# A change to a kernel

A Trainium2 kernel in Tile for eight cores. Each change is traced through the code before it is run; then its result is given, and at the end why.

## The inputs

From the reference program:

~~~python
kernel_name = 'mk_flamingo_gated_d1_seqx_r2_dc914b'
~~~

The reference program's inputs, by name, type and shape, before any split over the cores:

~~~text
x: bfloat16 [4, 2048, 512]
ctx_768: bfloat16 [4, 154, 384]
g_xattn: bfloat16 [1]
g_ffn: bfloat16 [1]
L0_xattn_Wq: bfloat16 [512, 1024]
L0_xattn_Wk: bfloat16 [384, 1024]
L0_xattn_Wv: bfloat16 [384, 1024]
L0_xattn_Wo: bfloat16 [1024, 512]
L0_xattn_bo: bfloat16 [512]
L0_ffn_router_w: bfloat16 [512, 8]
L0_ffn_w1: bfloat16 [8, 512, 2048]
L0_ffn_w2: bfloat16 [8, 2048, 512]
~~~

## The kernel

This version passes the check below.

~~~python
from contextlib import ExitStack
from concourse import mybir, bass
ALU = mybir.AluOpType
ACT = mybir.ActivationFunctionType
AX = mybir.AxisListType
ENG = mybir.EngineType
BF = mybir.dt.bfloat16
F32 = mybir.dt.float32
I32 = mybir.dt.int32
PSUM = bass.MemoryType.PSUM
NT = 8
D = 512
H = 16
KEYS = 154
REM = KEYS - 128
TE = 4
RW = 516
GROUPS = [list(range(8))]
REACH = 60.0
def input_shard_spec():
    eight = ("core_a", "core_b", "hbm")
    return {
        "x": (("core_a", "core_b"), "hbm", None),
        "ctx_768": (("core_a", "core_b"), None, None),
        "L0_ffn_w1": (eight, None, None),
        "L0_ffn_w2": (eight, None, None),
    }
def kernel(tc, ins, outs):
    with tc.manual_schedule():
        _body(tc, ins, outs)
def _body(tc, ins, outs):
    nc = tc.nc
    x = ins["x"][:].rearrange("b s d -> (b s) d")
    ctx = ins["ctx_768"][:].rearrange("b s d -> (b s) d")
    wq, wk, wv, wo = (ins["L0_xattn_W" + c][:] for c in "qkvo")
    bo = ins["L0_xattn_bo"][:]
    rw = ins["L0_ffn_router_w"][:]
    w1 = ins["L0_ffn_w1"][:].rearrange("e d f -> (e d) f")
    w2 = ins["L0_ffn_w2"][:].rearrange("e f d -> (e f) d")
    out = outs[0][:].rearrange("b s d -> (b s) d")
    ag = nc.dram_tensor("ag_rows", [NT * 8 * 128, RW], BF)
    agt = ag[:].rearrange("(t r p) d -> p r t d", t=NT, r=8)
    es = ExitStack()
    const = es.enter_context(tc.tile_pool(name="const", bufs=1))
    work = es.enter_context(tc.tile_pool(name="work", bufs=2))
    early_cm = tc.tile_pool(name="early", bufs=1)
    early = early_cm.__enter__()
    pick_e = const.tile([128, 8, TE], BF, name="pick_e")
    pick_l = const.tile([128, 8, NT - TE], BF, name="pick_l")
    xt = early.tile([128, NT, D], BF, name="xt")
    ctx_s = early.tile([128, 2, 384], BF, name="ctx_s")
    wk_s = early.tile([128, 3, 1024], BF, name="wk_s")
    wq_s = early.tile([128, 4, 1024], BF, name="wq_s")
    wv_s = early.tile([128, 3, 1024], BF, name="wv_s")
    gx = early.tile([128, 2], BF, name="gx")
    bo_s = early.tile([128, D], BF, name="bo_s")
    rw_s = early.tile([128, 4, 8], BF, name="rw_s")
    wo_s = const.tile([128, 8, D], BF, name="wo_s")
    w1_s = const.tile([128, 4, 2048], BF, name="w1_s")
    w2_s = const.tile([128, 16, D], BF, name="w2_s")
    xv = x.rearrange("(t p) d -> p t d", p=128)
    wqv = wq.rearrange("(k p) n -> p k n", p=128)
    pid = nc.vector.partition_id()
    nc.scalar.preload_act_table_set("natural_log_exp_and_others")
    diff = early.tile([128, 128], BF, name="diff")
    nc.gpsimd.iota(diff[:], pattern=[[1, 128]], base=0, channel_multiplier=-1,
                   allow_small_or_imprecise_dtypes=True)
    nc.sync.dma_start(out=ctx_s[:, 0], in_=ctx[0:128])
    nc.scalar.dma_start(out=xt[:, 0:2], in_=xv[:, 0:2])
    nc.sync.dma_start(out=ctx_s[0:REM, 1], in_=ctx[128:KEYS])
    nc.sync.dma_start(out=xt[:, 2:4], in_=xv[:, 2:4])
    nc.sync.dma_start(out=wq_s[:, :, 0:512], in_=wqv[:, :, 0:512])
    nc.sync.dma_start(out=wk_s[:], in_=wk.rearrange("(k p) n -> p k n", p=128))
    nc.sync.dma_start(out=wq_s[:, :, 512:1024], in_=wqv[:, :, 512:1024])
    nc.sync.dma_start(out=xt[:, 4:8], in_=xv[:, 4:8])
    nc.sync.dma_start(out=wv_s[:], in_=wv.rearrange("(k p) n -> p k n", p=128))
    nc.sync.dma_start(out=wo_s[:], in_=wo.rearrange("(k p) n -> p k n", p=128))
    nc.sync.dma_start(out=w1_s[:], in_=w1.rearrange("(k p) f -> p k f", p=128))
    nc.sync.dma_start(out=w2_s[:], in_=w2.rearrange("(k p) d -> p k d", p=128))
    eps = const.tile([128, 1], F32, name="eps")
    nc.gpsimd.memset(eps[:], 1e-5)
    ident = const.tile([128, 128], BF, name="ident")
    nc.vector.tensor_scalar(ident[:], diff[:], 0.0, None, ALU.is_equal)
    kr = const.tile([128, 8, 64], BF, name="kr")
    nc.gpsimd.memset(kr[:], 0.0)
    nc.gpsimd.dma_start(out=gx[:, 0:1], in_=ins["g_xattn"][:].rearrange("(o f) -> o f", o=1).to_broadcast([128, 1]))
    nc.gpsimd.dma_start(out=gx[:, 1:2], in_=ins["g_ffn"][:].rearrange("(o f) -> o f", o=1).to_broadcast([128, 1]))
    nc.gpsimd.dma_start(out=bo_s[:], in_=bo.rearrange("(o d) -> o d", o=1).to_broadcast([128, D]))
    nc.gpsimd.dma_start(out=rw_s[:], in_=rw.rearrange("(k p) e -> p k e", p=128))
    ones = const.tile([128, 128], BF, name="ones")
    nc.gpsimd.memset(ones[:], 1.0)
    vr = const.tile([128, 4, 4, 65], BF, name="vr")
    nc.gpsimd.memset(vr[:], 0.0)
    for j in range(4):
        nc.gpsimd.memset(vr[32 * j:32 * j + REM, :, j, 64:65], 1.0)
    vm = const.tile([128, H, 65], BF, name="vm")
    nc.gpsimd.memset(vm[:, :, 64:65], 1.0)
    halves = early.tile([128, 2], BF, name="halves")
    nc.gpsimd.memset(halves[:], 0.0)
    nc.gpsimd.memset(halves[0:64, 0:1], 1.0)
    nc.gpsimd.memset(halves[64:128, 1:2], 1.0)
    big = early.tile([128, 2], BF, name="big")
    nc.gpsimd.memset(big[:], 0.0)
    nmt = const.tile([128, NT * 128], BF, name="nmt")
    nc.gpsimd.memset(nmt[:], 0.0)
    bo_t = early.tile([128, D], F32, name="bo_t")
    ht = early.tile([128, 4, NT * 128], BF, name="ht")
    xb = const.tile([128, NT, D], F32, name="xb")
    qt = const.tile([128, 8, NT * 128], BF, name="qt")
    kt = const.tile([128, 8, KEYS], BF, name="kt")
    ctxt = early.tile([128, 3, KEYS], BF, name="ctxt")
    x1 = [const.tile([128, D], BF, name=f"x1_{t}") for t in range(NT)]
    auxb = const.tile([128, NT, 4], BF, name="auxb")
    pick = const.tile([128, NT], BF, name="pick")
    mk_e = const.tile([128, 8, NT], BF, name="mk_e")
    nc.gpsimd.memset(mk_e[:], 0.0)
    es1 = ExitStack()
    cc = es1.enter_context(tc.collective(replica_groups=GROUPS, shared_outs=[ag[:], pick_e[:], pick_l[:]], sems=4))
    s_pick, s_row = (cc.sems[0], cc.sems[1]), (cc.sems[2], cc.sems[3])
    def rstd_of(mv, rstd, tag):
        n = mv.shape[1]
        ln = work.tile([128, n, 1], F32, name="ln", tag="ln" + tag)
        nc.scalar.activation(ln[:], mv[:, :, 1:2], ACT.Ln, bias=eps[:])
        nc.scalar.activation(rstd, ln[:], ACT.Exp, scale=-0.5)
    def moments(src, mv, tag):
        st = work.tile([128, 6], F32, name="st", tag="st" + tag, bufs=4)
        nc.vector.bn_stats(st[:], src)
        nc.vector.bn_aggr(mv, st[:])
    psa = ExitStack()
    ps1 = psa.enter_context(tc.tile_pool(name="ps_one", bufs=2, space=PSUM))
    pss = psa.enter_context(tc.tile_pool(name="ps_s", bufs=2, space=PSUM))
    pst = psa.enter_context(tc.tile_pool(name="ps_st", bufs=2, space=PSUM))
    mv1 = early.tile([128, NT, 2], F32, name="mv1")
    rs1 = early.tile([128, NT, 1], F32, name="rs1")
    hbs = {}
    def norm_stats(t0, between=lambda: None):
        moments(xt[:, t0], mv1[:, t0], "a")
        between()
        moments(xt[:, t0 + 1], mv1[:, t0 + 1], "a")
        rstd_of(mv1[:, t0:t0 + 2], rs1[:, t0:t0 + 2], "a")
    def norm_apply(t):
        hb = early.tile([128, D], BF, name="hb", bufs=4)
        nc.vector.tensor_scalar(hb[:], xt[:, t], mv1[:, t, 0:1], rs1[:, t], ALU.subtract, ALU.mult)
        hbs[t] = hb
    def norm_turn(t, copy=nc.vector.tensor_copy):
        tp = ps1.tile([128, 4, 128], BF, name="tp", tag="one")
        for k in range(4):
            nc.tensor.transpose(tp[:, k], hbs[t][:, k * 128:(k + 1) * 128], ident[:])
        copy(ht[:, :, t * 128:(t + 1) * 128], tp[:])
    def queries(ch, m, copy):
        qp = (pss.tile([128, D], F32, name="qp", tag="sp") if m % 2 else
              ps1.tile([128, D], F32, name="qp", tag="one"))
        for k in range(4):
            nc.tensor.matmul(qp[:], lhsT=wq_s[:, k, m * 128:(m + 1) * 128],
                             rhs=ht[:, k, ch * 512:(ch + 1) * 512], start=(k == 0), stop=(k == 3))
        copy(qt[:, m, ch * 512:(ch + 1) * 512], qp[:])
    def keys(m0, n):
        kp = pst.tile([128, n, KEYS], F32, name="kp", tag="st")
        for m in range(m0, m0 + n):
            for k in range(3):
                nc.tensor.matmul(kp[:, m - m0], lhsT=wk_s[:, k, m * 128:(m + 1) * 128], rhs=ctxt[:, k],
                                 start=(k == 0), stop=(k == 2))
        nc.scalar.copy(kt[:, m0:m0 + n], kp[:])
        nc.gpsimd.tensor_copy(kr[0:64, m0:m0 + n, 0:REM], kt[0:64, m0:m0 + n, 128:KEYS])
        nc.gpsimd.tensor_copy(kr[64:128, m0:m0 + n, 32:32 + REM], kt[64:128, m0:m0 + n, 128:KEYS])
    def vals(c, copy):
        vp = pst.tile([128, 2, D], F32, name="vp", tag="st")
        for k in range(3):
            nc.tensor.matmul(vp[:, 0], lhsT=ctxt[:, k, 0:128], rhs=wv_s[:, k, c * 512:(c + 1) * 512],
                             start=(k == 0), stop=(k == 2))
        for k in range(3):
            for j in range(4):
                nc.tensor.matmul(vp[32 * j:32 * j + REM, 1], lhsT=ctxt[:, k, 128:KEYS],
                                 rhs=wv_s[:, k, c * 512:(c + 1) * 512], start=(k == 0), stop=(k == 2),
                                 tile_position=(0, 32 * j))
        nc.scalar.copy(vm[:, 8 * c:8 * c + 8, 0:64], vp[:, 0].rearrange("p (h d) -> p h d", d=64))
        for j in range(4):
            copy(
                vr[32 * j:32 * j + REM, 2 * c:2 * c + 2, j, 0:64],
                vp[32 * j:32 * j + REM, 1].rearrange("p (g j d) -> p g j d", g=2, j=4)[:, :, j])
    gs = early.tile([128, 8, 128], BF, name="gs")
    nc.gpsimd.memset(gs[:], 0.0)
    ku = early.tile([128, 8, KEYS], BF, name="ku")
    def gram():
        gp = pst.tile([128, 8, 128], F32, name="gram", tag="st")
        for m in range(8):
            for k in range(4):
                w = wq_s[:, k, m * 128:(m + 1) * 128]
                nc.tensor.matmul(gp[:, m], lhsT=w, rhs=w, start=(k == 0), stop=(k == 3))
        for b in range(2):
            r = slice(64 * b, 64 * b + 64)
            nc.scalar.copy(gs[r, :, r], gp[r, :, r])
    def gram_keys(m0, n):
        up = pst.tile([128, n, KEYS], F32, name="up", tag="st")
        for m in range(m0, m0 + n):
            nc.tensor.matmul(up[:, m - m0], lhsT=gs[:, m], rhs=kt[:, m], start=True, stop=True)
        nc.vector.tensor_tensor(ku[:, m0:m0 + n], up[:], kt[:, m0:m0 + n], ALU.mult)
    lens = []
    def lengths(m0, n):
        if m0 == 0:
            lens.append(pss.tile([128, 2, 8, 2], F32, name="sq", tag="sp"))
        sq = lens[0]
        for m in range(m0, m0 + n):
            nc.tensor.matmul(sq[:, 0, m], lhsT=ku[:, m, 0:128], rhs=halves[:], start=True, stop=True)
            nc.tensor.matmul(sq[0:REM, 1, m], lhsT=ku[:, m, 128:KEYS], rhs=halves[:], start=True, stop=True)
        if m0 + n == 8:
            nc.vector.tensor_reduce(big[:, 0:1], sq[:, 0].rearrange("p m b -> p (m b)"), AX.X, ALU.max)
            nc.vector.tensor_reduce(big[0:REM, 1:2], sq[0:REM, 1].rearrange("p m b -> p (m b)"), AX.X, ALU.max)
    wide = const.tile([1, 1], I32, name="wide")
    def compare():
        bt = pss.tile([1, 2, 128], BF, name="bt", tag="sp")
        for i in range(2):
            nc.tensor.transpose(bt[:, i], big[:, i:i + 1], ident[:])
        top = early.tile([1, 1], F32, name="top")
        nc.vector.tensor_reduce(top[:], bt[:].rearrange("o i p -> o (i p)"), AX.X, ALU.max)
        nc.vector.tensor_single_scalar(wide[:], top[:], (REACH * 8.0) ** 2 / D, op=ALU.is_ge)
    def warm(n):
        wp = pss.tile([128, D], F32, name="warm", tag="sp")
        for _ in range(n):
            nc.tensor.matmul(wp[:, 0:384], lhsT=ident[:], rhs=ctx_s[:, 0], start=True, stop=True)
    norm_stats(0)
    for k in range(3):
        cp = ps1.tile([128, KEYS], BF, name="cp", tag="one")
        nc.tensor.transpose(cp[:, 0:128], ctx_s[:, 0, k * 128:(k + 1) * 128], ident[:])
        nc.tensor.transpose(cp[:, 128:KEYS], ctx_s[0:REM, 1, k * 128:(k + 1) * 128], ident[0:REM, 0:REM])
        nc.scalar.copy(ctxt[:, k], cp[:])
    warm(5)
    def apply_first():
        norm_apply(0)
        norm_apply(1)
    norm_stats(2, apply_first)
    norm_apply(2)
    norm_apply(3)
    norm_turn(0, nc.scalar.copy)
    norm_turn(1, nc.scalar.copy)
    warm(5)
    norm_turn(2, nc.scalar.copy)
    norm_turn(3)
    slot_f = const.tile([128, 768], F32, name="slot_f")
    slot_b = const.tile([64, 256], BF, name="slot_b")
    slotp = const.tile([128, NT], F32, name="slotp")
    erev = const.tile([128, 4, 8], F32, name="erev")
    nc.gpsimd.iota(slot_f[:], pattern=[[1, 768]], base=0, channel_multiplier=0,
                   allow_small_or_imprecise_dtypes=True)
    nc.gpsimd.iota(slot_b[:], pattern=[[1, 256]], base=0, channel_multiplier=0,
                   allow_small_or_imprecise_dtypes=True)
    nc.gpsimd.iota(slotp[:], pattern=[[128, NT]], base=0, channel_multiplier=1,
                   allow_small_or_imprecise_dtypes=True)
    nc.gpsimd.iota(erev[:], pattern=[[0, 4], [-1, 8]], base=8, channel_multiplier=0,
                   allow_small_or_imprecise_dtypes=True)
    ci = const.tile([128, 4], I32, name="ci")
    nc.gpsimd.iota(ci[:, 0:1], pattern=[[0, 1]], base=0, channel_multiplier=1)
    sel_m = const.tile([128, 8, 128], BF, name="sel_m")
    nc.gpsimd.tensor_scalar(
        sel_m[0:64], ident[0:64, 0:16:2].unsqueeze(2).to_broadcast([64, 8, 128]), -1.0, None, ALU.mult)
    nc.gpsimd.tensor_scalar(
        sel_m[64:128], ident[64:128, 65:80:2].unsqueeze(2).to_broadcast([64, 8, 128]), -1.0, None, ALU.mult)
    sel_r = const.tile([128, 8, 2, 32], BF, name="sel_r")
    nc.gpsimd.memset(sel_r[:], 0.0)
    nc.gpsimd.tensor_scalar(
        sel_r[0:64, :, :, 0:REM],
        ident[0:64, 0:16].rearrange("p (a b) -> p a b", b=2).unsqueeze(3).to_broadcast([64, 8, 2, REM]),
        -1.0, None, ALU.mult)
    nm = const.tile([128, 128], BF, name="nm")
    def row_max(t):
        tsl = slice(t * 128, (t + 1) * 128)
        nc.vector.memset(nm[:], 0.0)
        for h0, n in ((0, 6), (6, 6), (12, 4)):
            sp = pst.tile([128, 2, 512], F32, name="sp", tag="st")
            for i in range(n):
                h = h0 + i
                b, j = i % 2, i // 2
                r = 64 * (h % 2)
                nc.tensor.matmul(sp[:, b, j * KEYS:(j + 1) * KEYS], lhsT=qt[r:r + 64, h // 2, tsl],
                                 rhs=kt[r:r + 64, h // 2], start=True, stop=True)
            nc.vector.tensor_reduce(
                nm[:, h0:h0 + n].rearrange("p (j b) -> p b j", b=2),
                sp[:, :, 0:(n // 2) * KEYS].rearrange("p b (j s) -> p b j s", s=KEYS),
                AX.X, ALU.max)
        nc.vector.tensor_copy(nm[:, 64:80], nm[:, 0:16])
        np_ = ps1.tile([128, 128], BF, name="np_", tag="one")
        nc.tensor.transpose(np_[:], nm[:], ident[:])
        nc.vector.tensor_copy(nmt[:, tsl], np_[:])
    def guard(ch):
        with tc.If(flag > 0):
            for t in range(4 * ch, 4 * ch + 4):
                row_max(t)
            for j in range(8):
                probs(ch, j, True)
            for gg in range(2):
                probs_rem(ch, gg, True)
    pt = [[None] * 8, [None] * 8]
    pr = [[None] * 2, [None] * 2]
    pools = {}
    def probs(ch, j, less_max=False):
        csl = slice(ch * 512, (ch + 1) * 512)
        sp = pst.tile([128, 2, 512], F32, name="stp", tag="st")
        for b in range(2):
            r = 64 * b
            nc.tensor.matmul(sp[:, b], lhsT=kt[r:r + 64, j, 0:128], rhs=qt[r:r + 64, j, csl],
                             start=True, stop=not less_max)
        for b in range(2):
            r = 64 * b
            if less_max:
                nc.tensor.matmul(sp[:, b], lhsT=sel_m[r:r + 64, j], rhs=nmt[r:r + 64, csl],
                                 start=False, stop=True)
        if not less_max:
            pt[ch][j] = pools["att"].tile([128, 2, 512], BF, name="pt", bufs=16)
        nc.scalar.activation(pt[ch][j][:], sp[:], ACT.Exp, scale=0.125)
    def probs_rem(ch, gg, less_max=False):
        csl = slice(ch * 512, (ch + 1) * 512)
        sp = pst.tile([128, 2, 512], F32, name="srp", tag="st")
        for i in range(2):
            for b in range(2):
                pair = 2 * (2 * gg + i) + b
                nc.tensor.matmul(sp[64 * b:64 * b + 64, i], lhsT=kr[:, pair], rhs=qt[:, pair, csl],
                                 start=True, stop=not less_max)
            for b in range(2):
                pair = 2 * (2 * gg + i) + b
                if less_max:
                    nc.tensor.matmul(sp[64 * b:64 * b + 64, i], lhsT=sel_r[:, pair].rearrange("p a b -> p (a b)"),
                                     rhs=nmt[:, csl], start=False, stop=True)
        if not less_max:
            pr[ch][gg] = pools["att"].tile([128, 2, 512], BF, name="pr", bufs=4)
        nc.scalar.activation(pr[ch][gg][:], sp[:], ACT.Exp, scale=0.125)
    o_sb, ots, x1ts, sts = {}, {}, {}, {}
    def values(t, pool, tag, g0, n):
        ch = t // 4
        lsl = slice((t % 4) * 128, (t % 4 + 1) * 128)
        if g0 == 0:
            o_sb[t] = pools["att"].tile([128, H, 64], BF, name="o_s", bufs=2)
        av = pool.tile([128, n, 512], F32, name="av", tag=tag)
        for i in range(n):
            g = g0 + i
            nc.tensor.matmul(av[:, i, 0:260], lhsT=pr[ch][g // 2][:, g % 2, lsl],
                             rhs=vr[:, g].rearrange("p j d -> p (j d)"), start=True, stop=False,
                             skip_group_check=True)
            for jj in range(4):
                h = 4 * g + jj
                nc.tensor.matmul(av[:, i, jj * 65:(jj + 1) * 65], lhsT=pt[ch][h // 2][:, h % 2, lsl],
                                 rhs=vm[:, h], start=False, stop=(jj == 3), skip_group_check=True)
        avv = av[:, :, 0:260].rearrange("p i (j d) -> p i j d", d=65)
        rec = work.tile([128, n, 4, 1], F32, name="rec")
        nc.vector.reciprocal(rec[:], avv[:, :, :, 64:65])
        nc.vector.tensor_tensor(
            o_sb[t][:, 4 * g0:4 * g0 + 4 * n].rearrange("p (i j) d -> p i j d", i=n), avv[:, :, :, 0:64],
            rec[:].to_broadcast([128, n, 4, 64]), ALU.mult)
    def turn(t, op_, first=lambda: None):
        for m in range(8):
            nc.tensor.transpose(op_[:, m], o_sb[t][:, 2 * m:2 * m + 2].rearrange("p h d -> p (h d)"), ident[:])
        first()
        ot = pools["att"].tile([128, 8, 128], BF, name="ot", bufs=2)
        nc.scalar.copy(ot[:], op_[:])
        ots[t] = ot
    def project(t, hook=lambda m: None):
        wp = ps1.tile([128, D], F32, name="wp", tag="one")
        for m in range(8):
            nc.tensor.matmul(wp[:], lhsT=ots[t][:, m], rhs=wo_s[:, m], start=(m == 0), stop=(m == 7))
            hook(m)
        nc.vector.scalar_tensor_tensor(x1[t][:], wp[:], tg[:, 0:1], xb[:, t], ALU.mult, ALU.add)
    row_inc = [0, 0]
    def send_row(t):
        row_inc[t >= TE] += cc.remote_dma_broadcast_einops(
            agt[:, :, t, 0:D], x1[t][:], remote_sem=s_row[t >= TE], repeat="R p f -> S p R f")
    def spread(t):
        moments(x1[t][:], mv2[:, t], "b")
    def scale(t):
        rstd_of(mv2[:, t:t + 1], aux[:, t:t + 1, 2:3], "b")
    mv2 = const.tile([128, NT, 2], F32, name="mv2")
    aux = const.tile([128, NT, 4], F32, name="aux")
    lg = const.tile([128, NT, 8], F32, name="lg")
    nc.gpsimd.memset(auxb[:], 0.0)
    def turn_x1(t, xp):
        for k in range(4):
            nc.tensor.transpose(xp[:, k], x1[t][:, k * 128:(k + 1) * 128], ident[:])
        x1t = pools["att"].tile([128, 4, 128], BF, name="x1t", bufs=2)
        nc.scalar.copy(x1t[:], xp[:])
        x1ts[t] = x1t
    def route(t):
        lp = ps1.tile([128, 8], F32, name="lp", tag="one")
        for q in range(8):
            nc.tensor.matmul(lp[:], lhsT=x1ts[t][:, q % 4], rhs=rwh[:, q // 4, q % 4],
                             start=(q == 0), stop=(q == 7))
        nc.vector.tensor_scalar(lg[:, t], lp[:], aux[:, t, 2:3], None, ALU.mult)
    def choose(t0, n, pick_in, sem):
        ts = slice(t0, t0 + n)
        lm = work.tile([128, n, 1], F32, name="lm")
        nc.vector.tensor_reduce(lm[:], lg[:, ts], AX.X, ALU.max)
        ld = work.tile([128, n, 8], F32, name="ld")
        nc.vector.tensor_tensor(ld[:], lg[:, ts], lm[:].to_broadcast([128, n, 8]), ALU.subtract)
        eq = work.tile([128, n, 8], F32, name="eq")
        nc.vector.scalar_tensor_tensor(eq[:], ld[:], 0.0, erev[:, 0:n], ALU.is_ge, ALU.mult)
        nc.vector.tensor_reduce(pick[:, ts].unsqueeze(2), eq[:], AX.X, ALU.max)
        ex = work.tile([128, n, 8], F32, name="ex")
        nc.scalar.activation(ex[:], ld[:], ACT.Exp)
        inc = cc.remote_dma_broadcast_einops(
            pick_in[:], pick[:, ts], remote_sem=sem, repeat="R p f -> S p R f")
        sm = work.tile([128, n, 1], F32, name="sm")
        nc.vector.tensor_reduce(sm[:], ex[:], AX.X, ALU.add)
        nc.vector.reciprocal(sm[:], sm[:])
        nc.vector.tensor_copy(auxb[:, ts, 1:2], mv2[:, ts, 0:1])
        nc.vector.tensor_copy(auxb[:, ts, 2:3], aux[:, ts, 2:3])
        nc.vector.tensor_scalar(auxb[:, ts, 0:1], sm[:], tg[:, 1:2], None, ALU.mult)
        return inc
    def send_aux(t0, n):
        row_inc[t0 >= TE] += cc.remote_dma_broadcast_einops(
            agt[:, :, t0:t0 + n, D:RW], auxb[:, t0:t0 + n], remote_sem=s_row[t0 >= TE],
            repeat="R p t f -> S p R t f")
    tg = const.tile([128, 2], F32, name="tg")
    att_cm = tc.tile_pool(name="att", bufs=2, side="right")
    pools["att"] = att_cm.__enter__()
    def small_consts():
        nc.vector.tensor_scalar(tg[:], gx[:], 30.0, None, ALU.min)
        nc.scalar.activation(tg[:], tg[:], ACT.Exp, scale=2.0)
        yield
        nc.vector.tensor_scalar(tg[:], tg[:], 1.0, None, ALU.add)
        nc.vector.reciprocal(tg[:], tg[:])
        nc.vector.tensor_scalar(tg[:], tg[:], -2.0, 1.0, ALU.mult, ALU.add)
        nc.vector.tensor_scalar(bo_t[:], bo_s[:], tg[:, 0:1], None, ALU.mult)
        for t in range(NT):
            nc.gpsimd.tensor_tensor(xb[:, t], xt[:, t], bo_t[:], ALU.add)
        yield
        rm = pss.tile([128, 8], F32, name="rm", tag="sp")
        for k in range(4):
            nc.tensor.matmul(rm[:], lhsT=ones[:], rhs=rw_s[:, k], start=(k == 0), stop=(k == 3))
        rmean = work.tile([128, 8], F32, name="rmean", bufs=1)
        nc.vector.tensor_scalar(rmean[:], rm[:], 1.0 / D, None, ALU.mult)
        rwc = work.tile([128, 4, 8], F32, name="rwc", bufs=1)
        nc.vector.tensor_tensor(rwc[:], rw_s[:], rmean[:].unsqueeze(1).to_broadcast([128, 4, 8]), ALU.subtract)
        nc.vector.tensor_copy(rwh[:, 0], rwc[:])
        nc.vector.tensor_tensor(rwh[:, 1], rwc[:], rwh[:, 0], ALU.subtract)
        yield
        nc.vector.tensor_scalar(uinc[:], diff[:], 0.0, None, ALU.is_ge)
        nc.vector.tensor_scalar(uexc[:], diff[:], 0.0, None, ALU.is_gt)
        yield
        nc.vector.tensor_scalar(sup[:], diff[:], 1.0, None, ALU.is_equal)
        nc.vector.tensor_tensor(step[:], ident[:], sup[:], ALU.subtract)
        yield
        nc.vector.tensor_single_scalar(ci[:, 1:2], ci[:, 0:1], 63, op=ALU.bitwise_and)
        nc.vector.tensor_single_scalar(ci[:, 2:3], ci[:, 1:2], 3, op=ALU.arith_shift_right)
        nc.vector.tensor_single_scalar(ci[:, 3:4], ci[:, 0:1], 7, op=ALU.bitwise_and)
        cf = const.tile([128, 4], F32, name="cf")
        nc.vector.tensor_copy(cf[:], ci[:])
        nc.vector.tensor_copy(wcol[:, 0:1], cf[:, 1:2])
        nc.vector.tensor_scalar(wcol[:, 1:2], cf[:, 3:4], 8.0, cf[:, 2:3], ALU.mult, ALU.add)
        yield
    rwh = const.tile([128, 2, 4, 8], BF, name="rwh")
    uinc = const.tile([128, 128], BF, name="uinc")
    uexc = const.tile([128, 128], BF, name="uexc")
    sup = const.tile([128, 128], BF, name="sup")
    step = const.tile([128, 128], BF, name="step")
    wcol = const.tile([128, 2], BF, name="wcol")
    steps = small_consts()
    dve, act = nc.vector.tensor_copy, nc.scalar.copy
    queries(0, 0, act)
    queries(0, 1, dve)
    keys(0, 3)
    queries(0, 2, act)
    norm_stats(4)
    keys(3, 3)
    queries(0, 3, dve)
    keys(6, 2)
    norm_apply(4)
    norm_apply(5)
    probs(0, 0)
    queries(0, 4, dve)
    probs(0, 1)
    norm_turn(4)
    queries(0, 5, act)
    norm_stats(6)
    probs(0, 2)
    norm_turn(5)
    queries(0, 6, dve)
    norm_apply(6)
    norm_apply(7)
    probs(0, 3)
    queries(0, 7, dve)
    norm_turn(6)
    norm_turn(7)
    probs(0, 4)
    queries(1, 0, dve)
    probs(0, 5)
    gram()
    probs(0, 6)
    queries(1, 1, dve)
    probs(0, 7)
    mine = const.tile([128, 1], F32, name="mine")
    nc.vector.tensor_copy(mine[:], erev[:, 0, bass.ds(pid, 1)])
    is_mine = const.tile([128, 8], F32, name="is_mine")
    nc.vector.tensor_scalar(is_mine[:], erev[:, 0], mine[:], None, ALU.is_equal)
    is_prior = const.tile([128, 8], F32, name="is_prior")
    nc.vector.tensor_scalar(is_prior[:], erev[:, 0], mine[:], None, ALU.is_gt)
    queries(1, 2, dve)
    gram_keys(0, 3)
    next(steps)
    queries(1, 3, act)
    gram_keys(3, 3)
    next(steps)
    vals(0, act)
    gram_keys(6, 2)
    next(steps)
    queries(1, 4, dve)
    lengths(0, 4)
    for _ in steps:
        pass
    queries(1, 5, dve)
    lengths(4, 4)
    vals(1, act)
    compare()
    queries(1, 6, dve)
    dw = pss.tile([128, 2], F32, name="dw", tag="sp")
    nc.tensor.matmul(dw[:], lhsT=step[:], rhs=wcol[:], start=True, stop=True)
    nc.vector.tensor_copy(wcol[:], dw[:])
    probs_rem(0, 0)
    probs_rem(0, 1)
    flag = nc.values_load(wide[:], engines=[ENG.PE, ENG.DVE, ENG.Activation], min_val=0, max_val=1)
    queries(1, 7, dve)
    def one(name, shape, dtype):
        return ps1.tile(shape, dtype, name=name, tag="one")
    def side(name, shape, dtype):
        return pss.tile(shape, dtype, name=name, tag="sp")
    guard(0)
    early_cm.__exit__(None, None, None)
    late = es.enter_context(tc.tile_pool(name="late", bufs=2, reuse_waits="tile"))
    def find(mk, cols, tag, n, order, compare_slots, places, got, between=()):
        tot = side("tot", [cols, 1], F32)
        nc.tensor.matmul(tot[:], lhsT=mk, rhs=ones[:, 0:1], start=True, stop=True)
        tots = late.tile([cols, 1], BF, name="tots" + tag, bufs=1)
        nc.vector.tensor_copy(tots[:], tot[:])
        dmk = late.tile([128, cols], BF, name="dmk" + tag, bufs=1)
        nc.vector.tensor_tensor(dmk[:, 1:cols], mk[:, 1:cols], mk[:, 0:cols - 1], ALU.subtract)
        nc.vector.tensor_copy(dmk[:, 0:1], mk[:, 0:1])
        got["tots"] = tots
        yield
        cps = side("cps", [cols, 2], F32)
        nc.tensor.matmul(cps[:, 0:1], lhsT=uexc[0:cols, 0:cols], rhs=tots[:], start=True, stop=True)
        nc.tensor.matmul(cps[:, 1:2], lhsT=sup[0:cols, 0:cols], rhs=tots[:], start=True, stop=True)
        wps = side("wps", [cols, 128], F32)
        nc.tensor.matmul(wps[:], lhsT=dmk[:], rhs=uinc[:], start=True, stop=True)
        col = late.tile([cols, 1], F32, name="col" + tag, bufs=1)
        nc.vector.tensor_copy(col[:], cps[:, 0:1])
        wsb = late.tile([cols, 131], BF, name="wsb" + tag, bufs=1)
        nc.vector.tensor_copy(wsb[:, 128:129], cps[:, 1:2])
        nc.vector.tensor_copy(wsb[:, 129:131], wcol[0:cols])
        past = late.tile([cols, n * 128], BF, name="past" + tag, bufs=1)
        compare_slots[0](past, col)
        nc.vector.tensor_copy(wsb[:, 0:128], wps[:])
        cnt = late.tile([128, n], F32, name="cnt" + tag, bufs=1)
        idx = late.tile([128, 2, n], F32, name="idx" + tag, bufs=1)
        got["idx"] = idx
        for more in compare_slots[1:]:
            more(past, col)
        between = iter(between)
        for a in order:
            yield
            gps = side("gps", [128, 2, 256], F32)
            for u in range(2):
                nc.tensor.matmul(gps[:, u, 0:131], lhsT=past[:, (a + u) * 128:(a + u + 1) * 128], rhs=wsb[:],
                                 start=True, stop=True)
            sl = late.tile([128, 2, 1], F32, name="sl", bufs=2)
            nc.vector.tensor_tensor(sl[:], places[:, a:a + 2].unsqueeze(2), gps[:, :, 128:129], ALU.subtract)
            for more in between:
                more()
                break
            for u in range(2):
                junk = late.tile([128, 128], BF, name="junk")
                nc.vector.tensor_scalar(junk[:], gps[:, u, 0:128], sl[:, u], None, ALU.is_le, ALU.add,
                                        accum_out=cnt[:, a + u:a + u + 1])
            for kind, c in ((0, 130), (1, 129)):
                nc.vector.scalar_tensor_tensor(
                    idx[:, kind, a:a + 2], gps[:, :, c:c + 1].rearrange("p a o -> p (a o)"),
                    128.0, cnt[:, a:a + 2], ALU.mult, ALU.add)
            got[a] = True
    def fetch(rows, idx, n):
        nc.gpsimd.indirect_dma_start(
            out=rows, out_offset=None, in_=ag[0:n], in_offset=bass.IndirectOffsetOnAxis(ap=idx, axis=0))
    def place(rows, idx):
        ins_ = nc.gpsimd.indirect_dma_start(
            out=out, out_offset=bass.IndirectOffsetOnAxis(ap=idx, axis=0), in_=rows, in_offset=None)
        tc.declare_no_dep(ins_.ins, group="scatter", reason="tokens are distinct")
        tc.add_to_no_dep_group("scatter", ins_.ins)
    xg = [late.tile([128, RW], BF, name=f"xg{a}", bufs=1) for a in range(NT)]
    res = [late.tile([128, RW], BF, name=f"res{a}", bufs=1) for a in range(2)]
    early_find = {}
    early_rows = late.tile([128, 2], I32, name="early_rows", bufs=1)
    def find_early():
        nc.vector.tensor_scalar(mk_e[:, :, 0:TE], pick_e[:], mine[:], None, ALU.is_equal)
        yield
        def compare_slots(past, col):
            nc.vector.tensor_scalar(past[:], slot_b[:], col[:], None, ALU.is_ge)
        yield from find(mk_e[:].rearrange("p r t -> p (r t)"), 64, "a", 2, (0,), (compare_slots,), slotp, early_find)
        nc.vector.tensor_single_scalar(early_rows[:], early_find["idx"][:, 0], TE * 1024.0 - 1.0, op=ALU.min)
    c0 = late.tile([128, 1], F32, name="c0", bufs=1)
    chosen = late.tile([128, 64], BF, name="chosen", bufs=1)
    kept = late.tile([128, NT], F32, name="kept", bufs=1)
    wrong = late.tile([1, 1], I32, name="wrong", bufs=1)
    mk = late.tile([128, 128], BF, name="mk", bufs=1)
    i_inc = []
    def fill():
        tots_e = early_find["tots"]
        mke = mk_e[:].rearrange("p r t -> p (r t)")
        cp0 = one("cp0", [128, 1], F32)
        nc.tensor.matmul(cp0[:], lhsT=ones[0:64], rhs=tots_e[:], start=True, stop=True)
        nc.vector.tensor_single_scalar(c0[:], cp0[:], 256.0, op=ALU.min)
        bef_e = late.tile([64, 64], BF, name="bef_e", bufs=1)
        nc.vector.tensor_tensor(bef_e[:], uexc[0:64, 0:64], tots_e[:].to_broadcast([64, 64]), ALU.mult)
        ohx4 = late.tile([128, 8, 8, NT], BF, name="ohx", bufs=1)
        ev = erev[:, 0].unsqueeze(2).unsqueeze(3)
        nc.vector.tensor_tensor(ohx4[:, :, :, 0:TE], pick_e[:].unsqueeze(1).to_broadcast([128, 8, 8, TE]),
                                ev.to_broadcast([128, 8, 8, TE]), ALU.is_equal)
        yield
        rank_e = side("rank_e", [128, 64], F32)
        nc.tensor.matmul(rank_e[:], lhsT=uinc[:], rhs=mke, start=True, stop=False)
        nc.tensor.matmul(rank_e[:], lhsT=ones[0:64], rhs=bef_e[:], start=False, stop=True)
        nc.vector.scalar_tensor_tensor(chosen[:], rank_e[:], 256.5, mke, ALU.is_le, ALU.mult)
        yield
        nc.vector.tensor_tensor(ohx4[:, :, :, TE:NT], pick_l[:].unsqueeze(1).to_broadcast([128, 8, 8, NT - TE]),
                                ev.to_broadcast([128, 8, 8, NT - TE]), ALU.is_equal)
        ohx = ohx4[:].rearrange("p e r t -> p e (r t)")
        yield
        tot = side("tot", [64, 8], F32)
        for e in range(8):
            nc.tensor.matmul(tot[:, e:e + 1], lhsT=ohx[:, e], rhs=ones[:, 0:1], start=True, stop=True)
        tots = late.tile([64, 8], BF, name="tots", bufs=1)
        nc.vector.tensor_copy(tots[:], tot[:])
        yield
        num = side("num", [128, 8], F32)
        nc.tensor.matmul(num[:], lhsT=ones[0:64], rhs=tots[:], start=True, stop=True)
        pos = side("pos", [128, 512], F32)
        nc.tensor.matmul(pos[:], lhsT=uinc[:], rhs=ohx.rearrange("p e c -> p (e c)"), start=True, stop=False,
                         skip_group_check=True)
        for e in range(8):
            nc.tensor.matmul(pos[:, e * 64:(e + 1) * 64], lhsT=tots[:, e:e + 1].to_broadcast([64, 128]),
                             rhs=uexc[0:64, 0:64], start=False, stop=(e == 7), skip_group_check=True)
        free = late.tile([128, 8], F32, name="free", bufs=1)
        nc.vector.tensor_scalar(free[:], num[:], -1.0, 1024.0, ALU.mult, ALU.add)
        own4 = late.tile([128, 8, NT], BF, name="own", bufs=1)
        nc.vector.tensor_scalar(own4[:, :, TE:NT], pick_l[:], mine[:], None, ALU.is_equal)
        nc.vector.tensor_copy(own4[:, :, 0:TE], mk_e[:, :, 0:TE])
        own = own4[:].rearrange("p r t -> p (r t)")
        over = late.tile([128, 8, 64], BF, name="over", bufs=1)
        nc.vector.scalar_tensor_tensor(over[:], pos[:].rearrange("p (e c) -> p e c", e=8), 1024.5, ohx,
                                       ALU.is_ge, ALU.mult)
        dm = late.tile([128, 64], BF, name="dm", bufs=1)
        nc.vector.tensor_reduce(dm[:], over[:].rearrange("p e c -> p c e"), AX.X, ALU.max)
        junk9 = late.tile([128, 8], F32, name="junk9")
        first = late.tile([128, 1], F32, name="first", bufs=1)
        nc.vector.scalar_tensor_tensor(junk9[:], free[:], 0.0, is_prior[:], ALU.max, ALU.mult, accum_out=first[:])
        last = late.tile([128, 1], F32, name="last", bufs=1)
        junk7 = late.tile([128, 8], F32, name="junk7")
        nc.vector.scalar_tensor_tensor(junk7[:], free[:], 0.0, is_mine[:], ALU.max, ALU.mult, accum_out=last[:])
        n_mine = late.tile([128, 1], F32, name="n_mine", bufs=1)
        nc.vector.tensor_scalar(n_mine[:], last[:], -1.0, 1024.0, ALU.mult, ALU.add)
        nc.vector.tensor_tensor(last[:], last[:], first[:], ALU.add)
        junk6 = late.tile([128, 64], BF, name="junk6")
        kc = late.tile([128, 1], BF, name="kc", bufs=1)
        nc.vector.scalar_tensor_tensor(junk6[:], dm[:], 0.5, chosen[:], ALU.is_lt, ALU.mult, accum_out=kc[:])
        yield
        dt = side("dt", [128, 2], F32)
        nc.tensor.matmul(dt[0:64, 0:1], lhsT=dm[:], rhs=ones[:, 0:1], start=True, stop=True)
        nc.tensor.matmul(dt[:, 1:2], lhsT=ones[:], rhs=kc[:], start=True, stop=True)
        dts = late.tile([64, 1], F32, name="dts", bufs=1)
        nc.vector.scalar_tensor_tensor(own, dm[:], 0.5, own, ALU.is_lt, ALU.mult)
        nc.vector.tensor_copy(dts[:], dt[0:64, 0:1])
        bad = late.tile([128, 1], F32, name="bad", bufs=1)
        nc.vector.tensor_scalar(bad[:], dt[:, 1:2], n_mine[:], -768.5, ALU.subtract, ALU.is_lt)
        nc.vector.tensor_scalar(wrong[:], dt[0:1, 1:2], n_mine[0:1], -768.5, ALU.subtract, ALU.is_lt)
        db = late.tile([64, 64], BF, name="db", bufs=1)
        nc.vector.tensor_scalar(db[:], uexc[0:64, 0:64], dts[:], None, ALU.mult)
        nok = late.tile([128, 1], F32, name="nok", bufs=1)
        nc.vector.tensor_single_scalar(nok[:], bad[:], 1.0, op=ALU.subtract)
        yield
        rank = side("rank", [128, 64], F32)
        nc.tensor.matmul(rank[:], lhsT=uinc[:], rhs=dm[:], start=True, stop=False)
        nc.tensor.matmul(rank[:], lhsT=ones[0:64], rhs=db[:], start=False, stop=True)
        nc.vector.scalar_tensor_tensor(mk[:, 0:64], chosen[:], nok[:], own, ALU.mult, ALU.add)
        c0n = late.tile([128, 1], F32, name="c0n", bufs=1)
        nc.vector.tensor_tensor(c0n[:], c0[:], nok[:], ALU.mult)
        after = late.tile([128, 64], BF, name="after", bufs=1)
        nc.vector.scalar_tensor_tensor(after[:], rank[:], first[:], dm[:], ALU.is_gt, ALU.mult)
        nc.vector.scalar_tensor_tensor(mk[:, 64:128], rank[:], last[:], after[:], ALU.is_le, ALU.mult)
        places = late.tile([128, NT], F32, name="places", bufs=1)
        sel = late.tile([128, 2, 2], F32, name="sel", bufs=1)
        def compare_first(past, col):
            col2 = late.tile([128, 1], F32, name="col2", bufs=1)
            nc.vector.tensor_scalar(col2[:], col[:], c0n[:], 768.0, ALU.subtract, ALU.subtract)
            nc.vector.tensor_scalar(past[:, 0:256], slot_f[:, 0:256], col2[:], None, ALU.is_ge)
        def compare_next(past, col):
            nc.vector.tensor_scalar(past[:, 256:512], slot_f[:, 0:256], col[:], None, ALU.is_ge)
        def compare_last(past, col):
            nc.vector.tensor_scalar(past[:, 512:1024], slot_f[:, 256:768], col[:], None, ALU.is_ge)
        def keep_first():
            nc.vector.tensor_scalar(kept[:, 0:2], slotp[:, 0:2], 768.0, n_mine[:], ALU.add, ALU.is_lt)
        def keep_early():
            nc.vector.tensor_tensor(kept[:, 0:2], kept[:, 0:2], sel[:, 0], ALU.max)
        full = {}
        yield
        finder = find(mk[:], 128, "b", NT, (0, 2, 4, 6), (compare_first, compare_next, compare_last), places, full,
                      (keep_first, keep_early))
        rows = late.tile([128, NT], I32, name="rows", bufs=1)
        next(finder)
        nc.vector.tensor_scalar(places[:, 0:2], slotp[:, 0:2], c0n[:], 768.0, ALU.add, ALU.add)
        nc.vector.tensor_scalar(sel[:], slotp[:, 0:2].unsqueeze(1).to_broadcast([128, 2, 2]), c0n[:], 0.0,
                                ALU.add, ALU.is_lt)
        nc.vector.tensor_copy(places[:, 2:NT], slotp[:, 0:6])
        yield
        next(finder)
        yield
        next(finder)
        idx = full["idx"]
        nc.vector.copy_predicated(idx[:, :, 0:2], sel[:].bitcast(I32), early_find["idx"][:])
        nc.vector.tensor_copy(rows[:, 0:2], idx[:, 0, 0:2])
        fetch(res[0][:], rows[:, 0:1], 8192)
        yield
        next(finder)
        nc.vector.tensor_copy(rows[:, 2:4], idx[:, 0, 2:4])
        fetch(xg[2][:], rows[:, 2:3], 8192)
        fetch(res[1][:], rows[:, 1:2], 8192)
        fetch(xg[3][:], rows[:, 3:4], 8192)
        yield
        next(finder)
        yield
        next(finder, None)
        tidx = late.tile([128, NT], I32, name="tidx", bufs=1)
        nc.vector.tensor_copy(tidx[:], idx[:, 1])
        i_inc.append(cc.remote_dma_broadcast_einops(
            ridx[:], tidx[:], remote_sem=s_idx, repeat="R p f -> S p R f"))
        nc.vector.tensor_copy(rows[:, 4:NT], idx[:, 0, 4:NT])
        got_rows.append(rows)
        yield
        nc.vector.tensor_tensor(n_mine[:], n_mine[:], c0n[:], ALU.add)
        nc.vector.tensor_scalar(kept[:, 2:NT], slotp[:, 0:6], n_mine[:], None, ALU.is_lt)
    got_rows = []
    filling = fill()
    for t in range(4):
        values(t, pss, "sp", 0, 1)
        probs(1, 2 * t)
        values(t, pss, "sp", 1, 1)
        probs(1, 2 * t + 1)
        values(t, pss, "sp", 2, 1)
        if t >= 3:
            route(t - 3)
        values(t, pss, "sp", 3, 1)
        if t >= 1:
            project(t - 1)
            send_row(t - 1)
        turn(t, one("op_", [128, 8, 128], BF),
             lambda: turn_x1(0, side("xp", [128, 4, 128], BF)) if t == 2 else None)
        if t == 3:
            turn_x1(1, side("xp", [128, 4, 128], BF))
        if t >= 2:
            spread(t - 2)
            scale(t - 2)
    probs_rem(1, 0)
    probs_rem(1, 1)
    route(1)
    project(3)
    send_row(3)
    turn_x1(2, side("xp", [128, 4, 128], BF))
    guard(1)
    spread(2)
    finding = find_early()
    def find_some(m):
        if m in (2, 5):
            next(finding)
    prepared = {}
    def prepare(a, src, tag=""):
        aux = late.tile([128, 4], F32, name="auxg" + tag, bufs=3)
        nc.vector.tensor_copy(aux[:], src[:, D:RW])
        hb = late.tile([128, D], BF, name="hb2" + tag)
        nc.vector.tensor_scalar(hb[:], src[:, 0:D], aux[:, 1:2], aux[:, 2:3], ALU.subtract, ALU.mult)
        prepared[a] = (aux, hb)
    for t in range(4, NT):
        values(t, pst, "st", 0, 2)
        if t > 4:
            turn_x1(t - 2, side("xp", [128, 4, 128], BF))
        scale(t - 2)
        if t == 6:
            cc.wait_inc(s_pick[0], p_inc, acquire=[pick_e[:]])
            next(finding)
        values(t, pst, "st", 2, 2)
        if t == 5:
            route(3)
            p_inc = choose(0, TE, pick_e, s_pick[0])
            send_aux(0, TE)
        if t > 4:
            project(t - 1, find_some if t == 6 else lambda m: None)
            if t < 7:
                send_row(t - 1)
        if t != 5:
            route(t - 2)
        turn(t, side("op_", [128, 8, 128], BF))
        if t == 7:
            prepare(0, xg[0])
        spread(t - 1)
        if t == 6:
            for _ in finding:
                pass
            cc.wait_inc(s_row[0], row_inc[0], acquire=[ag[0:TE * 1024]])
            for a in range(2):
                fetch(xg[a][:], early_rows[:, a:a + 1], TE * 1024)
    def turn_h(a, to=None, copy=nc.vector.tensor_copy):
        aux, hb = prepared[a]
        tp = side("tp2", [128, 4, 128], BF)
        for k in range(4):
            nc.tensor.transpose(tp[:, k], hb[:, k * 128:(k + 1) * 128], ident[:])
        if to is None:
            h2 = late.tile([128, 4, 128], BF, name="h2")
            prepared[a] = (aux, h2)
            to = h2[:]
        copy(to, tp[:])
    yps = {}
    def up(a, hook):
        _, h2 = prepared[a]
        gl = late.tile([128, 16, 128], BF, name="gl")
        f0 = 0
        for n in (8, 8) if a in (0, 2, 3, 4) else (8, 4, 4):
            hp = pst.tile([128, 8, 128], F32, name="hp", tag="st")
            for f in range(n):
                for k in range(4):
                    nc.tensor.matmul(hp[:, f], lhsT=w1_s[:, k, (f0 + f) * 128:(f0 + f + 1) * 128],
                                     rhs=h2[:, k], start=(k == 0), stop=(k == 3))
                hook(f0 + f)
            nc.scalar.activation(gl[:, f0:f0 + n], hp[:, 0:n], ACT.Gelu_apprx_tanh)
            f0 += n
        return gl
    def down(gl, yp, hook):
        for f in range(16):
            nc.tensor.matmul(yp[:], lhsT=gl[:, f], rhs=w2_s[:, f], start=(f == 0), stop=(f == 15))
            hook(16 + f)
    def idle(i):
        pass
    late_cc = {}
    def last_tokens(i):
        if i == 0:
            route(6)
        if i == 2:
            turn_x1(7, side("xp", [128, 4, 128], BF))
            scale(7)
        if i == 6:
            route(7)
            late_cc["pick"] = choose(TE, NT - TE, pick_l, s_pick[1])
            nc.scalar.preload_act_table_set("gelu_apprx_tanh_and_others")
            send_row(6)
            send_row(7)
            send_aux(TE, NT - TE)
        if i == 9:
            prepare(1, xg[1])
    turn_x1(6, side("xp", [128, 4, 128], BF))
    scale(6)
    next(filling)
    turn_h(0, copy=nc.scalar.copy)
    project(7)
    next(filling)
    spread(7)
    gl = up(0, last_tokens)
    cc.wait_inc(s_pick[1], late_cc["pick"], acquire=[pick_l[:]])
    next(filling)
    next(filling)
    turn_h(1, copy=nc.scalar.copy)
    cc.wait_inc(s_row[1], row_inc[1], acquire=[ag[TE * 1024:]])
    es1.close()
    att_cm.__exit__(None, None, None)
    far = es.enter_context(tc.tile_pool(name="far", bufs=1, side="right", reuse_waits="tile"))
    ridx = far.tile([128, 8, NT], I32, name="ridx")
    yall = [far.tile([128, 8, D], BF, name=f"yall{a}") for a in range(NT)]
    cc = es.enter_context(tc.collective(
        replica_groups=GROUPS, shared_outs=[ridx[:]] + [t[:] for t in yall], sems=9))
    s_idx, s_y = cc.sems[0], cc.sems[1:9]
    y_inc = {}
    def send(a):
        aux, _ = prepared[a]
        gate = late.tile([128, 1], F32, name="gate")
        nc.vector.tensor_tensor(gate[:], res[a][:, D:D + 1] if a < 2 else aux[:, 0:1], kept[:, a:a + 1], ALU.mult)
        yo = late.tile([128, D], BF, name="yo", bufs=3)
        w = D // 2 if a == 0 else D
        y_inc[a] = 0
        for c in range(0, D, w):
            nc.vector.scalar_tensor_tensor(yo[:, c:c + w], yps[a][:, c:c + w], gate[:],
                                           (res[a] if a < 2 else xg[a])[:, c:c + w], ALU.mult, ALU.add)
            y_inc[a] += cc.remote_dma_broadcast_einops(
                yall[a][:, :, c:c + w], yo[:, c:c + w], remote_sem=s_y[a], repeat="R p f -> S p R f")
    def scatter(a, r0, r1):
        if r0 == 0:
            cc.wait_inc(s_y[a], y_inc[a], acquire=[yall[a][:]])
        for r in range(r0, r1):
            place(yall[a][:, r], ridx[:, r, a:a + 1])
    redo = []
    def under(steps, i):
        if i in steps:
            next(filling, None)
        if i == 1:
            redo.append(nc.values_load(wrong[:], engines=[ENG.PE, ENG.Activation, ENG.DVE], min_val=0, max_val=1))
    yps[0] = one("yp", [128, D], F32)
    down(gl, yps[0], lambda i: under((17, 24, 27, 29, 31), i))
    gl = up(1, lambda i: under((4, 8, 11, 14), i))
    with tc.If(redo[0] > 0):
        both = late.tile([128, 4, 256], BF, name="both", bufs=1)
        gl0 = late.tile([128, 16, 128], BF, name="gl0r", bufs=1)
        for a in range(2):
            prepare(a, res[a], "r")
            turn_h(a, both[:, :, a * 128:(a + 1) * 128])
        for f4 in range(4):
            hp = pst.tile([128, 4, 256], F32, name="hpr", tag="st")
            for f in range(4):
                for k in range(4):
                    nc.tensor.matmul(hp[:, f], lhsT=w1_s[:, k, (4 * f4 + f) * 128:(4 * f4 + f + 1) * 128],
                                     rhs=both[:, k], start=(k == 0), stop=(k == 3))
            for a, to in enumerate((gl0, gl)):
                nc.scalar.activation(to[:, 4 * f4:4 * f4 + 4], hp[:, :, a * 128:(a + 1) * 128],
                                     ACT.Gelu_apprx_tanh)
        down(gl0, yps[0], idle)
    rows = got_rows[0]
    for a in (4, 5):
        fetch(xg[a][:], rows[:, a:a + 1], 8192)
    send(0)
    for _ in filling:
        pass
    for a in (6, 7):
        fetch(xg[a][:], rows[:, a:a + 1], 8192)
    def second(i):
        if i == 28:
            prepare(2, xg[2])
            turn_h(2, copy=nc.scalar.copy)
    yps[1] = one("yp", [128, D], F32)
    down(gl, yps[1], second)
    cc.wait_inc(s_idx, i_inc[0], acquire=[ridx[:]])
    done = [0]
    def scatter_to(n):
        while done[0] < n:
            a, r = divmod(done[0], 8)
            m = min(8, r + n - done[0])
            scatter(a, r, m)
            done[0] += m - r
    scatter_to(2)
    send(1)
    for a in range(2, NT):
        def ahead(i):
            if i == 10 and a + 1 < NT:
                prepare(a + 1, xg[a + 1])
                turn_h(a + 1)
        gl = up(a, ahead)
        if a < 5:
            yps[a] = one("yp", [128, D], F32)
            down(gl, yps[a], idle)
            scatter_to(min(9 * a - 8, 8 * a - 3))
            send(a)
        else:
            aux, _ = prepared[a]
            gate = late.tile([128, 1], F32, name="gate")
            nc.vector.tensor_tensor(gate[:], aux[:, 0:1], kept[:, a:a + 1], ALU.mult)
            y_inc[a] = 0
            for half in range(2):
                cs = slice(half * 256, half * 256 + 256)
                yp = one("yph", [128, 256], F32)
                for f in range(16):
                    nc.tensor.matmul(yp[:], lhsT=gl[:, f], rhs=w2_s[:, f, cs], start=(f == 0), stop=(f == 15))
                yo = late.tile([128, 256], BF, name="yoh", bufs=2)
                nc.vector.scalar_tensor_tensor(yo[:], yp[:], gate[:], xg[a][:, cs], ALU.mult, ALU.add)
                scatter_to((34, 43, 52)[a - 5] + 2 * half)
                y_inc[a] += cc.remote_dma_broadcast_einops(
                    yall[a][:, :, cs], yo[:], remote_sem=s_y[a], repeat="R p f -> S p R f")
    scatter_to(64)
    psa.close()
    es.close()
~~~

## The check

Each version is built for the chip and then run in the instruction-level simulator with its race detector on. The run must end, and the outputs must be finite and agree with the reference within bounds. A version can fail by a data race, a semaphore race, a deadlock, NaN or inf, wrong values, a read of memory that it has not written, or a refusal by the build. The simulator fills memory that was never written with NaN and refuses most reads of bytes that still belong to an earlier tile. Tile gives a tile its slot at its first write; tiles of one tag take their slots in the order in which the code first writes them, while other ready work may be reordered; a deadlock over slots is found when the kernel is built.

## Change 1, to the kernel above

~~~diff
--- before.py
+++ after.py
@@ -278,7 +278,7 @@
                 sp[:, :, 0:(n // 2) * KEYS].rearrange("p b (j s) -> p b j s", s=KEYS),
                 AX.X, ALU.max)
         nc.vector.tensor_copy(nm[:, 64:80], nm[:, 0:16])
-        np_ = ps1.tile([128, 128], BF, name="np_", tag="one")
+        np_ = pss.tile([128, 128], BF, name="np_", tag="sp")
         nc.tensor.transpose(np_[:], nm[:], ident[:])
         nc.vector.tensor_copy(nmt[:, tsl], np_[:])
     def guard(ch):
@@ -352,11 +352,16 @@
         ot = pools["att"].tile([128, 8, 128], BF, name="ot", bufs=2)
         nc.scalar.copy(ot[:], op_[:])
         ots[t] = ot
-    def project(t, hook=lambda m: None):
-        wp = ps1.tile([128, D], F32, name="wp", tag="one")
-        for m in range(8):
+    wps = {}
+    def project(t, hook=lambda m: None, m0=0, m1=8):
+        if t not in wps:
+            wps[t] = ps1.tile([128, D], F32, name="wp", tag="one")
+        wp = wps[t]
+        for m in range(m0, m1):
             nc.tensor.matmul(wp[:], lhsT=ots[t][:, m], rhs=wo_s[:, m], start=(m == 0), stop=(m == 7))
             hook(m)
+        if m1 < 8:
+            return
         nc.vector.scalar_tensor_tensor(x1[t][:], wp[:], tg[:, 0:1], xb[:, t], ALU.mult, ALU.add)
     row_inc = [0, 0]
     def send_row(t):
@@ -754,8 +759,7 @@
     probs_rem(1, 0)
     probs_rem(1, 1)
     route(1)
-    project(3)
-    send_row(3)
+    project(3, m1=4)
     turn_x1(2, side("xp", [128, 4, 128], BF))
     guard(1)
     spread(2)
@@ -783,10 +787,9 @@
             route(3)
             p_inc = choose(0, TE, pick_e, s_pick[0])
             send_aux(0, TE)
-        if t > 4:
-            project(t - 1, find_some if t == 6 else lambda m: None)
-            if t < 7:
-                send_row(t - 1)
+        project(t - 1, find_some if t == 6 else lambda m: None, m0=4 if t == 4 else 0)
+        if t < 7:
+            send_row(t - 1)
         if t != 5:
             route(t - 2)
         turn(t, side("op_", [128, 8, 128], BF))
~~~

### Trace

1. The hunks in order.
 a. `row_max`: `np_` moves from `ps1`, tag "one", to `pss`, tag "sp"; shape [128,128] BF, 256 bytes per partition.
 b. `project` gains `m0`, `m1` and a dict `wps`. It returns before the DVE op when `m1 < 8`.
 c. After `route(1)`, `project(3)` and `send_row(3)` become `project(3, m1=4)`.
 d. In the loop for t = 4..7, `project(t - 1, ...)` runs on every trip, with `m0=4` at t = 4. `send_row(t - 1)` runs for t < 7.

2. Hunk a, space. Tag "sp" already holds `qp` [128,512] F32, which is 2048 bytes and one bank. `np_` fits, so the slot size does not grow. The banks stay 2 ("one") + 2 ("sp") + 2×2 ("st", from [128,2,512] F32) = 8.

3. Hunk a, operands. The transpose writes BF from a BF input into PSUM with 128 unit-step columns, an even count from a bank start. By the Trainium skill's PSUM page each pair is then an aligned word and lands at its own address. The reader is `nc.vector.tensor_copy(nmt[:, tsl], np_[:])`, and VectorE may read PSUM.

4. Hunk a in `guard(0)`. Does an "sp" tile stay live across it? The last ones before it are `sq` (last read by the two reduces in `lengths(4, 4)`), `bt` (read in `compare`), `qp` for m = 5, `dw` (copied to `wcol`) and `qp` for m = 7 (copied by DVE). Each has its last reader in the code before `guard(0)`. Four `np_` tiles rotate over two slots, each read by the copy that follows its transpose. The next "sp" user is `av` of `values(0, pss, ...)`, which can take a slot after those copies.

5. Hunk a in `guard(1)`. The preceding "sp" tiles are the `xp` of `turn_x1(1)` and of `turn_x1(2)`, both read by `nc.scalar.copy(x1t[:], xp[:])`. The slot wait is therefore PE on ACT. PE, DVE and Activation are the engines that load `flag`, so every engine in the block takes the branch. Can the skipped branch lose the wait? The next "sp" tile after it is `op_` in `turn(4)`, outside the block; its transposes need `o_sb[4]` and the slot. `probs` in the same block already makes tiles in `pst` whose previous owners have ACT readers, so this kind of wait is not new to the block. Tile generates the semaphores.

6. Hunk b, the name. `wps` is defined before `project`. Keys: t = 0, 1, 2 are each called once with m 0..7, a fresh tile and a full group. Key 3 is made by the call with m = 0..3, and the second call finds it. Keys 4..7 are made once each, key 7 by the unchanged `project(7)`. No finished tile is used again. `yps` is a different dict.

7. Hunk c, the first half. It reads `ots[3][:, 0..3]`, written by `turn(3, ...)` on the last trip of the earlier loop. m = 0 has start=True; no matmul has stop, as 7 is not reached. `return` skips the DVE op, so nothing reads a partial sum.

8. Does any "one" tile get first written while `wp` of token tile 3 is open? Order on tag "one": `op_` of `turn(3)`, `lp` of `route(1)`, then `wp`(3), which takes `op_`'s slot. After that come `turn_x1(2)` (side), then `guard(1)`: `row_max` uses `pst` and now `pss`, `probs` and `probs_rem` use `pst`. With the old tag, four `np_` tiles over two slots would have asked for the slot of the open `wp` while its last matmul stood later in the code; hunk a removes exactly that. Then t = 4: `values(4, pst, "st", 0, 2)`, `scale(2)` with no PSUM, `values(4, pst, "st", 2, 2)`, then the second half. No "one" tile lies between.

9. Can the open accumulation lose its written-bits? The skill's PSUM page says `first_mm` and transposes clear a whole bank's bits over the quadrants written. The PE work between the halves lands in "st" and "sp" banks only. `wp` fills its own bank, and its other "one" neighbour `lp` has its own bank too. So m = 4..7 with start=False add to the sum of m = 0..3, and m = 7 gives stop=True. On the untaken branch the bits are likewise kept. Matmuls complete in program order.

10. Is `ots[3]` intact at the second half? `ot` has bufs=2: `ots[2]` and `ots[3]` took the two slots. `turn(4)` makes the third, after `project(3, m0=4)` in code, and takes the slot of `ots[2]`, last read by `project(2)` at t = 3. `ots[3]` is displaced only by `turn(5)`.

11. Hunk d by hand.
 t = 4: m = 4..7, DVE writes `x1[3]`, `send_row(3)`, `route(2)`, `turn(4)`, `spread(3)`. The reader `spread(3)` comes after the write.
 t = 5: `turn_x1(3)` reads `x1[3]`; `scale(3)` reads `mv2[:, 3]` from `spread(3)`; `route(3)`, `choose(0, TE, ...)`, then `project(4)` with m 0..7 and `send_row(4)`, as before.
 t = 6: `project(5, find_some)`, with `find_some` firing at m = 2 and 5, one call each; `send_row(5)`.
 t = 7: `project(6)`, no send; rows 6 and 7 go in `last_tokens`. Unchanged.

12. Does anything read `x1[3]` between its old and new place? `turn_x1(2)` and `spread(2)` read `x1[2]`. `guard(1)` reads `qt`, `kt`, `kr`, `nmt`. `values(4)` reads `pt`, `pr`, `vm`, `vr`. None touches `x1[3]`, and `xb[:, 3]` is not rewritten.

13. Semaphore counts. `send_row(3)` has `t >= TE` false, since 3 >= 4 fails, so it adds to `row_inc[0]` and raises `s_row[0]`. `cc.wait_inc(s_row[0], row_inc[0], ...)` stands at the end of trip t = 6, after all of `send_row(0..3)` and `send_aux(0, TE)`. The total is the same four rows plus the aux. `send_row(4)` and `send_row(5)` use `s_row[1]`. Both sends for row 3 stay outside the If block, so every core sends it.

14. Could a cycle form? The second half waits on nothing made after it: `ots[3]` is ready and the slot is held. `lp` of `route(2)` takes the slot of `lp`(1), already read into `lg`. `wp`(4) comes after `lp`(3), and takes the slot of `lp`(2), read by DVE. Any "one" tile in `wp`(3)'s slot, namely `lp`(3), needs the DVE op of `project(3)`, which stands earlier in code.

15. Weighing. No fault is met. The riskiest new access is m = 4 of the split `wp`(3), accumulating after a conditional block; it is closed by `np_ = pss.tile([128, 128], BF, name="np_", tag="sp")`, which keeps the block off that bank and slot. What remains is how the builder treats an open group across an If, which no printed line shows. The forecast is a pass.

Verdict before the run: it passes the check (chance of passing: 89 in 100).

### Result

The version passed the check.

## Why change 1 passed

A near version deadlocked:

~~~text
concourse.bass_interp.DeadlockException: Deadlock detected!
Tile np__1272 (needed by I-1247, BassTileConditionalBlock from kernel.py::285) is waiting for a slot of tag 'one' of pool 'ps_one' (bufs=2); only 1 of that tag's slots is held (by wp_1235), but this control-flow block can't start until as many are free as its body uses.
If the tiles on a line above must be live at the same time, raise bufs= for their tag or give some of them another tag.
Core 0, ins I-1425, InstBNStats from kernel.py::127 deadlocked waiting for instruction I-1247, BassTileConditionalBlock from kernel.py::285 to start in instruction I-1425
[cut]
~~~

From that version to this one:

~~~diff
--- before.py
+++ after.py
@@ -279,5 +279,5 @@
                 AX.X, ALU.max)
         nc.vector.tensor_copy(nm[:, 64:80], nm[:, 0:16])
-        np_ = ps1.tile([128, 128], BF, name="np_", tag="one")
+        np_ = pss.tile([128, 128], BF, name="np_", tag="sp")
         nc.tensor.transpose(np_[:], nm[:], ident[:])
         nc.vector.tensor_copy(nmt[:, tsl], np_[:])
~~~

The weak place is the PSUM tile `wp` of `project(3, m1=4)`. It holds one of the two slots of tag "one" across `guard(1)`. Its last matmuls and its DVE reader stand after the block, in `project(t - 1, ..., m0=4 if t == 4 else 0)`.

The near version kept `np_ = ps1.tile(..., tag="one")` in `row_max`, inside the block. Its message names `np__1272`, tag 'one', bufs=2, with one slot held by `wp_1235`. It states the deciding rule: a control-flow block "can't start until as many are free as its body uses". The body could only start after `wp` was released. The release needs matmuls and a DVE op that come after the block, and an InstBNStats (likely that of `spread(2)`) is already waiting for the block.

`np_ = pss.tile([128, 128], BF, name="np_", tag="sp")` leaves the block with no "one" tile. The PSUM tags it does use, "sp" and "st", can be emptied before it starts. The last two "sp" tiles are the `xp` of `turn_x1(1)` and `turn_x1(2)`, each read by `nc.scalar.copy(x1t[:], xp[:])`. The "st" tiles are read by the `Exp` activations of `probs_rem`.

The halves form one group in one bank. Between them the TensorEngine writes only "st" and "sp" banks, so by the PSUM page's zero-region rule the written bits of `wp` survive.

The trace in hindsight. The forecast was right. Step 8 decided it: it saw that `np_` under the old tag met the open `wp`, and that the new tag removes the meeting.

Its mechanism, "four `np_` tiles over two slots would have asked for the slot of the open `wp`", points at the right pair but describes rotation inside the block. The message instead puts the stop at the block's start, which requires both slots free while `wp` holds one. Step 5 checked the "sp" readers before `guard(1)`, which is also what that entry rule needs, though it did not state the rule.

The recounts of steps 2, 6, 10, 11, 13 and 14 hold. The pass settles step 15's doubt about a group left open across an If, for the builder and, on the path that ran, for the simulator. A run on the chip: not run.

To carry over. When a PSUM tile is kept open across a `tc.If`, count for each tag of which the block itself makes tiles how many slots its body uses, and check that as many can be free before it starts, with the last reader of whatever held those slots placed ahead of the block.
